# A change to a kernel

A Trainium2 kernel in Tile. Each change is traced through the code before it is run; then its result is given, and at the end why.

## The inputs

From the reference program:

~~~python
kernel_name = 'mk_conv_preact_d4_conv_nhwc256_0eda12'
~~~

The reference program's inputs, by name, type and shape:

~~~text
x: float32 [8, 32, 32, 256]
L0_conv_Wq: float32 [256, 256]
L0_conv_Wk: float32 [256, 256]
L0_conv_Wv: float32 [256, 256]
L0_conv_Wo: float32 [256, 256]
L0_conv_ln_g: float32 [32]
L0_conv_ln_b: float32 [32]
L1_conv_W_up: float32 [1024, 256]
L1_conv_conv_w: float32 [512, 1, 4]
L1_conv_conv_b: float32 [512]
L1_conv_Wq: float32 [128, 4, 4]
L1_conv_Wk: float32 [128, 4, 4]
L1_conv_Wv: float32 [128, 4, 4]
L1_conv_W_i: float32 [8, 1536]
L1_conv_b_i: float32 [8]
L1_conv_W_f: float32 [8, 1536]
L1_conv_b_f: float32 [8]
L1_conv_norm_w: float32 [512]
L1_conv_skip: float32 [512]
L1_conv_W_down: float32 [256, 512]
L2_conv_qkv_w: float32 [768, 256]
L2_conv_qkv_b: float32 [768]
L2_conv_proj_w: float32 [256, 256]
L2_conv_proj_b: float32 [256]
L2_conv_rpb: float32 [8, 13, 13]
L3_conv_w_qkv: float32 [768, 256]
L3_conv_w_qn: float32 [32]
L3_conv_w_kn: float32 [32]
L3_conv_w_wp: float32 [16, 256]
L3_conv_b_wp: float32 [16]
L3_conv_w_on: float32 [256]
L3_conv_w_out: float32 [256, 256]
~~~

## The kernel

This version passes the check below. Parts that the changes do not touch are left out, as marked.

~~~python
import math
import numpy as np
import concourse.bacc as bacc
import concourse.bass as bass
import concourse.tile as tile
from concourse import mybir
from concourse.bass_utils import run_bass_kernel_spmd
F32 = mybir.dt.float32
AF = mybir.ActivationFunctionType
ALU = mybir.AluOpType
AX = mybir.AxisListType
PSUM = bass.MemoryType.PSUM
P = 128
SIDE = 32
L = SIDE * SIDE
C = 256
HEADS = 8
HALF = 512
# ... lines 19 to 21 left out
def shape_constants():
    f = np.float32
    p = np.arange(P)
# ... lines 25 to 27 left out
    ).astype(f)
    same = (p[:, None] // 32 == p[None] // 32).astype(np.float64)
    k["k_hd"] = np.stack([np.eye(P) - same / 32, same / 32], 1).astype(f)
    half = (1.0 / (f(10000.0) ** np.linspace(0.0, 1.0, 16, dtype=f))).astype(f)
    angle = np.repeat(half, 2)[p % 32]
    ang = (np.arange(63, dtype=f)[None] * angle[:, None]).astype(f).astype(np.float64)
    sign = np.where(p % 2 == 0, -1.0, 1.0)[:, None]
    lam = np.log(1.0 - 2.0 ** (-2.0 - 5.0 * np.arange(HEADS) / HEADS))
    i = np.arange(SIDE)
    dist = np.abs(i[:, None] - i[None])
    s = 1.0 / np.sqrt(np.exp(lam[:, None, None] * dist).sum(-1))
    n = (s * 32.0 ** -0.5)[np.arange(8).reshape(2, 4)[:, p // 32]]
    k["k_rot"] = np.concatenate(
        [np.cos(ang), np.sin(ang) * sign, n.transpose(1, 0, 2).reshape(P, 64)], 1
    ).astype(f)
    delta = np.arange(-28, 32)
# ... lines 44 to 47 left out
    k["k_ret"] = m.reshape(HEADS, P, 60 * 32).transpose(1, 0, 2).astype(f)
    head = (p[:, None] // 64 == p[None] // 64).astype(np.float64)
    k["k_l1"] = np.stack(
        [
            np.where(p[:, None] <= p[None], 0.0, MASK_OUT),
            p[:, None] // 4 == p[None] // 4,
            np.eye(P) - head / 64,
        ],
        1,
    ).astype(f)
    two = (p[:, None] // 64 == np.arange(2)[None]).astype(f)
    k["k_l1_sel"] = np.concatenate([two / 64, np.zeros((P, 30))], 1).astype(f)
    idx = near_index()
    k["k_win2"] = np.where(idx >= 0, 0.0, -MASK_OUT).astype(f)
    q, kn = np.arange(64), np.arange(NWIN)
    dr = kn[None] // 14 - (q // 8)[:, None] - 3
    dc = kn[None] % 14 - (q % 8)[:, None] - 3
    ok = (abs(dr) <= 3) & (abs(dc) <= 3)
    r = np.sqrt(dr.astype(f) ** 2 + dc.astype(f) ** 2)
    win = np.stack([np.where(ok, r, 0.0), np.where(ok, 0.0, -MASK_OUT)], 1)
# ... lines 68 to 77 stand in the diff
def _wt(w):
    t = np.asarray(w).T
    return t.reshape(t.shape[0] // P, P, t.shape[1]).transpose(1, 0, 2)
def _cols(v):
    return np.asarray(v).reshape(-1, P).T
def layouts(inputs):
    i = {n: np.asarray(v) for n, v in inputs.items()}
    x = i["x"]
    a = {}
    a["x"] = x.reshape(-1, C).T.reshape(2, P, -1).transpose(1, 0, 2)
    a["l0_w"] = np.stack([_wt(i["L0_conv_W" + n]) for n in "qkvo"], 1)
    a["l0_gb"] = np.stack([i["L0_conv_ln_g"], i["L0_conv_ln_b"]], 1)
    a["l1_up"] = _wt(i["L1_conv_W_up"])
    a["l1_upn"] = i["L1_conv_W_up"][: 4 * P].reshape(4, P, C).transpose(1, 0, 2)
    a["l1_down"] = _wt(i["L1_conv_W_down"])
# ... lines 93 to 113 left out
    a["l2_rpb"] = np.where(idx[:, None] >= 0, rpb[:, idx].transpose(1, 0, 2), 0.0).astype(
# ... lines 115 to 126 left out
class Base:
    def __init__(self, nc, pool, a):
        self.nc = nc
        idg = pool.tile([P, 2, P], F32, name="idg")
        nc.sync.dma_start(idg, a["k_id"])
        self.ident = idg[:, 0, :]
        self.g8 = idg[:, 1, :]
        self.eps5 = pool.tile([P, 1], F32, name="eps5")
        nc.vector.memset(self.eps5, 1e-5)
        self.mhalf = pool.tile([P, 2], F32, name="mhalf")
        nc.vector.memset(self.mhalf, -0.5)
def group_norm(K, x, out, wk, ps_tile):
    nc = K.nc
    st = wk.tile([P, 2, 2, 6], F32, name="gn_st")
    mv = wk.tile([P, 2, 2], F32, name="gn_mv")
    for c in range(2):
        for h, hs in halves():
            nc.vector.bn_stats(st[:, c, h, :], x[:, c, hs])
# ... lines 145 to 148 left out
    ps = ps_tile("gn_ps")
    nc.tensor.matmul(ps[:, 0:2], K.g8, mv[:, :, 0], start=True, stop=True)
# ... lines 151 to 154 left out
    nc.tensor.matmul(ps[:, 2:4], K.g8, q, start=True, stop=True)
    nc.scalar.activation(rs, ps[:, 2:4], AF.Sqrt, bias=K.eps5)
    nc.vector.reciprocal(rs, rs)
    nc.vector.scalar_tensor_tensor(gm, gm, -1.0, rs, ALU.mult, ALU.mult)
    for c in range(2):
        nc.gpsimd.tensor_scalar(
            out(c), x[:, c, :], rs[:, c : c + 1], gm[:, c : c + 1], ALU.mult, ALU.add
        )
def norm_image(K, x, xn, wk, ps):
    nc = K.nc
    st = wk.tile([P, 2, 2, 6], F32, name="gn_st")
    mv = wk.tile([P, 2, 2], F32, name="gn_mv")
    for c in range(2):
        for h, hs in halves():
            nc.vector.bn_stats(st[:, c, h, :], x[:, c, hs])
# ... lines 170 to 173 left out
    nc.tensor.matmul(ps[:, 0:2], K.g8, mv[:, :, 0], start=True, stop=True)
# ... lines 175 to 178 left out
    nc.tensor.matmul(ps[:, 2:4], K.g8, q, start=True, stop=True)
    nc.vector.tensor_scalar(rs, ps[:, 2:4], 1e-5, None, ALU.add)
    nc.gpsimd.tensor_tensor(rs, rs, K.mhalf[:, 0:2], ALU.pow)
    nc.vector.scalar_tensor_tensor(gm, gm, -1.0, rs, ALU.mult, ALU.mult)
    for c in range(2):
        nc.gpsimd.tensor_scalar(
            xn[:, c, :], x[:, c, :], rs[:, c : c + 1], gm[:, c : c + 1], ALU.mult, ALU.add
        )
    return rs, gm
class Fillers:
    def __init__(self):
        self.units = []
        self.last = 0
    def add(self, at, unit):
        self.units.append((at, self.last, unit))
        self.last += 1
# ... lines 195 to 201 left out
def layer0(tc, K, src, dst, n_img, a):
    nc = tc.nc
    with tc.tile_pool(name="l0c", bufs=1) as cp, tc.tile_pool(
        name="l0w", bufs=1
    ) as wk, tc.tile_pool(name="l0p", bufs=1, space=PSUM) as pp:
# ... lines 207 to 211 left out
        ones = cp.tile([P, 32], F32, name="ones32")
        wv = cp.tile([P, 2, C], F32, name="wv")
        def load(b):
            x = wk.tile([P, 2, L], F32, name="x", bufs=3)
            nc.sync.dma_start(x, src[:, :, b * L : (b + 1) * L])
# ... lines 217 to 226 left out
        nc.vector.memset(ones, 1.0)
        wm = cp.tile([P, 2, HEADS], F32, name="wm")
        w2 = w[:, 2].rearrange("p k (h d) -> p k h d", h=HEADS)
        nc.vector.tensor_reduce(wm, w2, AX.X, ALU.add)
        nc.vector.tensor_scalar(wm, wm, 1.0 / 32, None, ALU.mult)
        for k in range(2):
            nc.vector.tensor_sub(
                wv[:, k].rearrange("p (h d) -> p h d", h=HEADS), w2[:, k],
                wm[:, k].unsqueeze(2).to_broadcast([P, HEADS, 32]),
            )
        def pair(name):
            return pp.tile([P, 2, HALF], F32, tag="s", name=name, bufs=3)
# ... lines 239 to 246 left out
        fill = Fillers()
        def norm(b):
            xn[b] = wk.tile([P, 2, L], F32, name="xn")
            group_norm(
                K, x[b], lambda c: xn[b][:, c, :], wk,
                lambda name: pair(name)[:, 0, :],
            )
        def values(b, u):
            if u == 0:
                v[b] = wk.tile([P, 8, C], F32, name="v", bufs=2)
            ps = pair("v_ps")
            for t in range(4):
                tok = slice((4 * u + t) * P, (4 * u + t + 1) * P)
                for kc in range(2):
                    nc.tensor.matmul(
                        flat(ps)[:, t * C : (t + 1) * C], xn[b][:, kc, tok], wv[:, kc],
                        start=kc == 0, stop=kc == 1,
                    )
            nc.scalar.copy(
                v[b][:, 4 * u : 4 * u + 4, :].rearrange("p t c -> p (t c)"), flat(ps)
            )
        def project(b, s, c):
# ... lines 269 to 271 left out
            for h, hs in halves():
                for kc in range(2):
                    nc.tensor.matmul(
                        ps[:, h], w[:, s, kc, c * P : (c + 1) * P], xn[b][:, kc, hs],
# ... lines 276 to 285 left out
            else:
                nc.gpsimd.tensor_add(xc, xc, sh)
                o = 126 + 32 * c
                nc.gpsimd.tensor_mul(
                    v3(d), v3(xc), rot[:, o : o + 32].unsqueeze(2).to_broadcast([P, 32, 32])
                )
        def tail(b, c):
# ... lines 293 to 295 left out
            nc.scalar.activation(d, d, AF.Square, scale=math.sqrt(1e-5))
# ... lines 297 to 299 left out
            def var():
                ps = pair("var_ps")
                for h, hs in halves():
                    nc.tensor.matmul(ps[:, h], hd[:, 1, :], sq[:, hs], start=True, stop=True)
                fac = wk.tile([P, L], F32, name="fac")
                nc.scalar.activation(fac, flat(ps), AF.Ln)
                nc.scalar.activation(fac, fac, AF.Exp, scale=-0.5)
                nc.vector.tensor_mul(fac, flat(m), fac)
                nc.scalar.activation(
                    hT[b][:, c, :], fac, AF.Gelu, bias=gb[:, 1:2], scale=gb[:, 0:1]
                )
            return var
        def output(b, m):
            ps = pair("o_ps")
            for h, hs in halves():
                for kc in range(2):
                    nc.tensor.matmul(
                        ps[:, h], w[:, 3, kc, m * P : (m + 1) * P], hT[b][:, kc, hs],
# ... lines 318 to 322 left out
        def prepare(b, at):
            fill.add(at, lambda: norm(b))
            fill.add(at + 3, lambda: project(b, 1, 0))
            fill.add(at + 5, lambda: project(b, 0, 0))
            fill.add(at + 8, lambda: values(b, 0))
            fill.add(at + 10, lambda: values(b, 1))
            fill.add(at + 18, lambda: project(b, 1, 1))
            fill.add(at + 20, lambda: project(b, 0, 1))
        quads = [
            (b, c, h, kb)
            for b in range(n_img)
# ... lines 334 to 337 left out
        e, ea, acc = {}, {}, {}
# ... lines 339 to 354 left out
        def sums(n):
            b, c, h, kb = quads[n]
            if kb == 0:
                acc["sm"] = pp.tile([P, HALF], F32, tag="sm", name="sm")
            for j in range(4):
                g = slice(32 * j, 32 * j + 32)
                nc.tensor.matmul(
                    acc["sm"][g, :], ones, ea[n, j // 2][:, j % 2, :],
# ... lines 363 to 365 left out
            if kb == 7:
                if h == 0:
                    dn[b, c] = wk.tile([P, 2, HALF], F32, name="dn")
                nc.vector.tensor_scalar(
                    dn[b, c][:, h], acc["sm"], 1.0, 50000.0, ALU.max, ALU.min
                )
                if h == 1:
                    var = tail(b, c)
                    fill.add(n + 6, var)
                    if c == 1:
                        fill.add(n + 11, lambda: output(b, 0))
                        fill.add(n + 12, lambda: output(b, 1))
        def nums(n):
            b, c, h, kb = quads[n]
            if kb == 0:
                acc["num"] = pp.tile([P, HALF], F32, tag="num", name="num")
            for j in range(4):
                g = slice(32 * j, 32 * j + 32)
                vc = slice(c * P + 32 * j, c * P + 32 * j + 32)
                nc.tensor.matmul(
                    acc["num"][g, :], v[b][:, kb, vc], e[n, j // 2][:, j % 2, :],
# ... lines 387 to 389 left out
            if kb == 7:
                if h == 0:
                    nm[b, c] = wk.tile([P, 2, HALF], F32, name="nm", bufs=2)
                nc.scalar.copy(nm[b, c][:, h], acc["num"])
        with tc.manual_schedule(engines={mybir.EngineType.PE}):
# ... lines 395 to 397 left out
            values(0, 0)
            values(0, 1)
            fill.add(2, lambda: project(0, 1, 1))
            fill.add(4, lambda: project(0, 0, 1))
            N = len(quads)
            for n in range(N + 2):
                if n % 32 == 0 and n // 32 + 1 < n_img:
# ... lines 405 to 407 left out
                if n < N:
# ... lines 409 to 411 left out
                if 1 <= n <= N:
                    nums(n - 1)
                fill.emit(n)
            fill.flush()
NCH = 4
DH = 64
def layer1(tc, K, src, dst, n_img, a):
    nc = tc.nc
    NS = 2 * n_img
    GRP = min(4, n_img)
    with tc.tile_pool(name="l1c", bufs=1) as cp, tc.tile_pool(
        name="l1w", bufs=1
    ) as wk, tc.tile_pool(
        name="l1p", bufs=1, space=PSUM
    ) as pp, tc.manual_schedule(
        engines={mybir.EngineType.PE, mybir.EngineType.Activation}
    ):
        def ring(name):
            return pp.tile([P, HALF], F32, tag="m", name=name, bufs=4)
        x, xn, xm, xa, sz, conv = ({} for _ in range(6))
        def load_x(s):
            x[s] = wk.tile([P, 2, HALF], F32, name="x", bufs=4)
            nc.sync.dma_start(x[s], src[:, :, s * HALF : (s + 1) * HALF])
        load_x(0)
        load_x(1)
        def const(name, key):
            t = cp.tile(list(a[key].shape), F32, name=name)
# ... lines 439 to 466 left out
        for c in range(4):
            full = []
            for s in range(3):
                t = wk.tile([P, P], F32, name=f"full{s}")
                nc.vector.tensor_mul(
                    t.rearrange("p (n o) -> p n o", o=4),
                    blk[:, s, c, :].unsqueeze(1).to_broadcast([P, 32, 4]), bm3,
                )
                full.append(t)
            ps = ring("gw_ps")
# ... lines 477 to 484 left out
            ps = ring("bd_ps")
# ... lines 486 to 490 left out
            ps = ring("wv_ps")
# ... lines 492 to 499 left out
        gn = cp.tile([P, n_img, 2, 2], F32, name="gn")
        part = {}
        def norm(b, step):
# ... lines 503 to 511 left out
            elif step == 1:
                mv = part[b]
                q = wk.tile([P, 2], F32, name="gn_q", bufs=2)
                ps = ring("gn_ps")
                nc.tensor.matmul(ps[:, 0:2], K.g8, mv[:, :, 0], start=True, stop=True)
# ... lines 517 to 521 left out
            else:
                ps = ring("gn_ps")
                nc.tensor.matmul(ps[:, 0:2], K.g8, part.pop(b), start=True, stop=True)
                nc.vector.tensor_scalar(rs, ps[:, 0:2], 1e-5, None, ALU.add)
                nc.gpsimd.tensor_tensor(rs, rs, K.mhalf[:, 0:2], ALU.pow)
                nc.vector.scalar_tensor_tensor(gm, gm, -1.0, rs, ALU.mult, ALU.mult)
        def normed(s):
            b = s // 2
            xn[s] = wk.tile([P, 2, HALF], F32, name="xn", bufs=3)
            for c in range(2):
                nc.gpsimd.tensor_scalar(
                    xn[s][:, c], x[s][:, c], gn[:, b, 0, c : c + 1], gn[:, b, 1, c : c + 1],
                    ALU.mult, ALU.add,
# ... lines 535 to 537 left out
        NG = n_img // GRP
# ... lines 539 to 543 left out
        def up(s, m):
            ps = ring("up_ps")
# ... lines 546 to 561 left out
        def convolve(s, c):
            ps = gp.tile([P, HALF], F32, name="cv", bufs=4)
            conv[s, c] = ps
            nc.scalar.activation(
                ps, xm[s][:, c, 0:HALF], AF.Identity,
                bias=par[:, c, 4:5], scale=par[:, c, 0:1],
            )
            for k in range(1, 4):
                nc.vector.scalar_tensor_tensor(
                    ps, xm[s][:, c, k : k + HALF], par[:, c, k : k + 1], ps,
                    ALU.mult, ALU.add,
# ... lines 573 to 583 left out
        def gates(s):
            ps = ring("gate_ps")[:, 0:P]
# ... lines 586 to 596 left out
            b, h = divmod(s, 2)
# ... lines 598 to 607 left out
        def rows_sum(i):
# ... lines 609 to 619 left out
            nc.scalar.activation(sp, f, AF.Abs, bias=gbias[0:NR, 1:2])
            nc.vector.tensor_scalar(f, f, gbias[0:NR, 1:2], 0.0, ALU.add, ALU.min)
            nc.scalar.activation(sp, sp, AF.Exp, scale=-1.0)
            nc.scalar.activation(sp, sp, AF.Ln, bias=epsn[0:NR, 1:2])
            nc.vector.tensor_tensor_scan(lc, f, sp, 0.0, ALU.add, ALU.subtract)
            nc.vector.scalar_tensor_tensor(
                av, av, gbias[0:NR, 0:1], lc, ALU.add, ALU.subtract
# ... lines 627 to 629 left out
            ends = by_chunk(cm[:, 1:])[:, :, P - 1 : P].to_broadcast([NR, 2 * NCH, P])
            starts = by_chunk(cm[:, 0:L])[:, :, 0:1].to_broadcast([NR, 2 * NCH, P])
# ... lines 632 to 634 left out
        def rows_exp(i):
            av, w, r, low, _ = row.pop(i)
            nc.scalar.preload_act_table_set("natural_log_exp_and_others")
            for t in (r, w, low):
                nc.scalar.activation(t, t, AF.Exp)
            nc.sync.dma_start(rowd[i][1], r)
            nc.sync.dma_start(rowd[i][2], low)
            ps = ring("col_ps")[:, 0 : 2 * 2 * NCH * NR].rearrange(
                "p (i t n) -> p i t n", i=2, n=NR
            )
            for j, t in enumerate((av, w)):
                for k in range(2 * NCH):
                    nc.tensor.transpose(
                        ps[:, j, k], t[:, k * P : (k + 1) * P], K.ident[0:NR, 0:NR]
                    )
            nc.vector.tensor_copy(cols[i], ps)
        with tc.tile_pool(name="l1g", bufs=1, space=PSUM) as gp:
# ... lines 652 to 655 left out
            for u in range(4 * NS + 3):
                s, c = divmod(u, 4)
                if s < NS:
# ... lines 659 to 663 left out
                    if s % 2 == 0 and b < n_img and c < 3:
# ... lines 665 to 667 left out
                if u >= 2 and u - 2 < 4 * NS:
                    silu_a(*divmod(u - 2, 4))
# ... lines 670 to 673 left out
                i, k = divmod(u - 8 * GRP, 8 * GRP)
# ... lines 675 to 684 left out
        values = [cp.tile([P, 4, 2, 66], F32, name=f"vt{i}") for i in range(2)]
        for i in range(2):
            nc.gpsimd.memset(states[i], 0.0)
            nc.gpsimd.memset(values[i][:, :, :, DH:], 0.0)
            for p in range(2):
                nc.gpsimd.memset(values[i][:, :, p, DH + p : DH + p + 1], 1.0)
# ... lines 691 to 693 left out
        N = NCH * NS
        def load(s):
            b, h = divmod(s, 2)
# ... lines 697 to 715 left out
        def maxima(n):
            b, t = divmod(n, 2 * NCH)
# ... lines 718 to 721 left out
        def masked(n):
            nc.gpsimd.tensor_sub(
                dt[n], cmask.unsqueeze(1).unsqueeze(1).to_broadcast([P, 4, 2, P]), dt[n]
            )
        def decays(n, cs):
            b, t = divmod(n, 2 * NCH)
            for c in cs:
                for p in range(2):
                    r = 8 * (b % GRP) + 2 * c + p
                    nc.scalar.activation(
                        dt[n][:, c, p], dt[n][:, c, p], AF.Exp,
                        bias=cols[b // GRP][:, 0, t, r : r + 1],
# ... lines 734 to 737 left out
        def queries(n):
            s = n // NCH
            ps = ring("g_ps").rearrange("p (c n) -> p c n", c=4)
# ... lines 741 to 747 left out
        def keys(n):
# ... lines 749 to 751 left out
            ps = ring("xt_ps")
            for c in range(4):
                nc.tensor.transpose(ps[:, c * P : (c + 1) * P], xa[s][:, c, tok(n)], K.ident)
# ... lines 755 to 757 left out
            nc.vector.tensor_mul(
                xaw[n].rearrange("p (c q d) -> p c q d", c=4, q=2),
                ps.rearrange("p (c q d) -> p c q d", c=4, q=2),
                w.unsqueeze(3).to_broadcast([P, 4, 2, DH]),
            )
        def value(n):
            s = n // NCH
            ps = ring("vt_ps")
# ... lines 766 to 770 left out
            nc.scalar.copy(
                values[n % 2][:, :, :, 0:DH],
                ps.rearrange("p (c q d) -> p c q d", c=4, q=2),
            )
        with tc.tile_pool(name="l1s", bufs=1, space=PSUM) as sp_:
# ... lines 776 to 789 left out
            def within(n):
# ... lines 791 to 795 left out
                d, vt = dt.pop(n), values[n % 2]
# ... lines 797 to 838 left out
            def update(n):
# ... lines 840 to 843 left out
                w, vt, new = xaw.pop(n), values[n % 2], states[(n + 1) % 2]
                ps = ring("kv_ps").rearrange("p (c d) -> p c d", c=4)
# ... lines 846 to 861 left out
                e = rb[s][:, :, t * P + P - 1 : t * P + P].to_broadcast([P, 4, 130])
# ... lines 863 to 869 left out
            def spread_rows(s):
                r = nrow[s]
                nc.scalar.activation(
                    r, r, AF.Square, bias=epsn[:, 0:1], scale=math.sqrt(1e-5)
                )
                ps = ring("var_ps")
# ... lines 876 to 881 left out
                nc.scalar.activation(r, r, AF.Exp, scale=-0.5)
            def finish(s, i):
                ps = [ring("bc_ps") for _ in range(2)]
# ... lines 885 to 887 left out
                for j in range(2):
# ... lines 889 to 891 left out
                    nc.vector.scalar_tensor_tensor(
                        h, xa[s][:, c], par[:, c, 5:6], ps[j], ALU.mult, ALU.add
                    )
                    nc.gpsimd.tensor_mul(h, h, sz[s][:, c])
            def down(s, m):
                ps = ring("dn_ps")
# ... lines 898 to 905 left out
            def units(n, k):
                s, t = divmod(n, NCH)
# ... lines 908 to 910 left out
                at = 3 * t + k
                if at == 1:
                    spread_rows(s)
                elif at in (3, 5):
                    finish(s, (at - 3) // 2)
                elif at in (9, 10):
                    down(s, at - 9)
            def prefetch(n):
                s, t = divmod(n, NCH)
# ... lines 920 to 935 left out
            for n in range(N):
# ... lines 937 to 941 left out
                if n + 3 < N:
                    maxima(n + 3)
                if n + 2 < N:
                    masked(n + 2)
                scores(n)
                if n + 1 < N:
                    queries(n + 1)
                units(n, 0)
                if n + 1 < N:
# ... lines 951 to 955 left out
                if n + 1 < N:
# ... lines 957 to 960 left out
            for n in range(N, N + NCH):
# ... lines 962 to 964 left out
class Pair:
    def __init__(self, rows, col, krs, kc, nr, nc, off):
        self.rows, self.col, self.krs, self.kc = rows, col, krs, kc
        self.nr, self.nc, self.nk, self.off = nr, nc, nr * nc, off
        if self.nk <= P:
            self.parts = [(0, nr, self.nk)]
        else:
            n = (nr + 1) // 2
            self.parts = [(0, n, (nr - n) * nc), (nr - n, n, n * nc)]
        self.np = self.parts[0][1] * nc
    def token(self, g):
        return 8 * self.rows[g] * SIDE + 8 * self.col
    def block(self, g):
        return 4 * self.col + self.rows[g]
def near_span(k):
    lo = min(max(8 * k - 3, 0), SIDE - 7)
    return lo, min(8 * k + 4, SIDE - 7) + 7 - lo
def near_pairs():
    pairs, offs, size = [], {}, 0
    for rows in ((0, 3), (1, 2)):
        for col in range(4):
# ... lines 986 to 991 left out
            pairs.append(Pair(rows, col, krs, kc, nr, nc, offs[key]))
    return pairs, size
# ... lines 994 to 999 left out
def near_index():
    pairs, size = near_pairs()
    start = np.clip(np.arange(SIDE) - 3, 0, SIDE - 7)
    idx = np.full((P, size), -1, np.int64)
    for t in pairs:
        for g in range(2):
            q = np.arange(64)
            qi, qj = 8 * t.rows[g] + q // 8, 8 * t.col + q % 8
            kn = np.arange(t.nk)
            ki, kj = t.krs[g] + kn // t.nc, t.kc + kn % t.nc
            dr = ki[None] - start[qi][:, None]
            dc = kj[None] - start[qj][:, None]
            ok = (dr >= 0) & (dr < 7) & (dc >= 0) & (dc < 7)
            at = (ki[None] - qi[:, None] + 6) * 13 + kj[None] - qj[:, None] + 6
            idx[64 * g : 64 * g + 64, t.off : t.off + t.nk] = np.where(ok, at, -1)
    return idx
# ... lines 1016 to 1023 stand in the diff
        self.e, self.mx, self.pts = {}, {}, {}
        self.q, self.k, self.v, self.o = {}, {}, {}, {}
        self.slot, at = {}, 0
        for t in sorted(pairs, key=lambda t: len(t.parts)):
# ... lines 1028 to 1034 stand in the diff
        if n not in self.e:
            self.e[n] = self.wk.tile([P, 4, NWIN], F32, name="e", bufs=self.ebufs)
        return self.e[n]
    def scores(self, n, bias, scale):
        nc = self.nc
        b, c, t = self.groups[n]
        s = [self.pp.tile([P, HALF], F32, tag=f"s{j}", name=f"s{j}") for j in range(4)]
        q, k = self.q[b, c], self.k[b, c]
        for g in range(2):
            for j in range(4):
                ch = slice(32 * j, 32 * j + 32)
                nc.tensor.matmul(
                    grid(s[j][64 * g : 64 * g + 64, : t.nk], t.nc),
                    q[ch, 64 * t.block(g) : 64 * t.block(g) + 64],
                    k[ch, t.krs[g] : t.krs[g] + t.nr, t.kc : t.kc + t.nc],
                    start=True, stop=True,
                )
        e = self.prob(n)
        self.mx[n] = self.wk.tile([P, 4], F32, name="mx", bufs=self.ebufs)
        for j in range(4):
            nc.vector.tensor_tensor_reduce(
                e[:, j, : t.nk], in0=s[j][:, : t.nk], in1=bias(n, j), scale=scale,
                scalar=3.0e38, op0=ALU.add, op1=ALU.min,
                accum_out=self.mx[n][:, j : j + 1],
            )
# ... lines 1060 to 1081 stand in the diff
        w = len(t.parts) * P
        e = self.e.pop(n)
        pts = self.wk.tile([P, 2, HALF], F32, name="pts", bufs=3)
        self.pts[n] = pts
        for i in range(2):
            ps = self.ring("pt")
            for j in range(2):
                for k, (r0, nr, used) in enumerate(t.parts):
                    at = j * w + k * P
                    nc.tensor.transpose(
                        ps[: t.np, at : at + P],
                        e[:, 2 * i + j, r0 * t.nc : (r0 + nr) * t.nc], self.K.ident,
                    )
            copies[i](pts[: t.np, i, : 2 * w], ps[: t.np, : 2 * w])
    def values(self, n):
        nc = self.nc
        b, c, t = self.groups[n]
        np_ = len(t.parts)
# ... lines 1100 to 1129 stand in the diff
                d.tensor, d.offset,
                [d.ap[0], [t.token(1) - t.token(0), 2], [SIDE, 8], [1, 8]],
# ... lines 1132 to 1149 stand in the diff
        for t in pairs:
            src = strip(t.col)
            for g in range(2):
                for r0, nr, used in t.parts:
                    r = t.krs[g] + r0
                    self.nc.tensor.transpose(
                        ps[:w, n * P : n * P + P],
                        src[:, r * t.nc : (r + nr) * t.nc], self.K.ident,
                    )
                    n += 1
        at = self.slot[pairs[0]]
        copy(
            dst[:w, at : at + n, :], ps[:w, : n * P].rearrange("p (s c) -> p s c", c=P)
        )
def layer2(tc, K, src, dst, n_img, a):
    nc = tc.nc
    sc = 32.0**-0.5
    pairs, nbias = near_pairs()
# ... lines 1168 to 1174 stand in the diff
            nc.sync.dma_start(t, src[:, :, b * L : (b + 1) * L])
            return t
        x[0] = load(0, "x")
        w = cp.tile([P, 2, 768], F32, name="wqkv2")
        nc.sync.dma_start(w, a["l2_qkv"])
        par = cp.tile([P, 8], F32, name="par2")
        nc.sync.dma_start(par, a["l2_par"])
        win = cp.tile([P, nbias], F32, name="win2")
        nc.sync.dma_start(win, a["k_win2"])
        bias = cp.tile([P, HEADS, nbias], F32, name="bias2")
        for h in range(HEADS):
            nc.sync.dma_start(bias[:, h], a["l2_rpb"][:, h])
            nc.gpsimd.tensor_sub(bias[:, h], win, bias[:, h])
        wp = cp.tile([P, 2, C], F32, name="wp2")
        nc.sync.dma_start(wp, a["l2_proj"])
        nc.vector.tensor_scalar(par[:, 0:2], par[:, 0:2], -sc, None, ALU.mult)
        def norm(b):
            xn[b] = wk.tile([P, 2, L], F32, name="xn")
            norm_image(K, x.pop(b), xn[b], wk, st.ring("gn_ps"))
        def project(b, s, c, h):
            if h == 0:
# ... lines 1196 to 1199 left out
                elif s == 1:
                    st.k[b, c] = grid(d, SIDE)
                else:
                    vT[b, c] = d
            d = cur[s]
            ps = st.ring("qkv_ps")
# ... lines 1206 to 1212 left out
            if s == 0:
                nc.scalar.activation(
                    d.rearrange("p (c i j) -> p i c j", c=4, j=8)[:, 16 * h : 16 * h + 16],
                    ps.rearrange("p (i c j) -> p i c j", c=4, j=8),
                    AF.Identity, bias=bs, scale=-sc,
# ... lines 1218 to 1220 left out
            if s == 1:
                nc.scalar.activation(d, ps, AF.Identity, bias=bs)
                return
            nc.vector.tensor_scalar(d, ps, bs, None, ALU.add)
            if h == 1:
                t = wk.tile([P, 1600], F32, name="strips")
                strips[b, c] = t
                v = vT.pop((b, c))
                def cols(off, step, n):
                    x = v[:, off : off + 1]
                    return bass.AP(x.tensor, x.offset, [x.ap[0], [step, 2], [SIDE, SIDE], [1, n]])
# ... lines 1232 to 1238 left out
        vunits = [[t for t in pairs if len(t.parts) == 1]]
        vunits += [[t] for t in pairs if len(t.parts) == 2]
        soff = [(0, 352), (704, 448), (1152, 448), (352, 352)]
        def vturn(b, c, u):
            if u == 0:
                st.v[b, c] = wk.tile([P, st.slots, P], F32, name="v", bufs=2)
            def strip(col):
                o, n = soff[col]
                return strips[b, c][:, o : o + n]
            st.value_unit(strip, st.v[b, c], vunits[u], nc.scalar.copy)
        def output(b, m, h):
            if m == 0 and h == 0:
                xr[b] = load(b, "xr")
            hs = slice(h * HALF, (h + 1) * HALF)
            ps = st.ring("pr_ps")
            for kc in range(2):
                nc.tensor.matmul(
                    ps, wp[:, kc, m * P : (m + 1) * P], st.o[b, kc][:, hs],
                    start=kc == 0, stop=kc == 1,
                )
            nc.vector.scalar_tensor_tensor(
                xr[b][:, m, hs], ps, par[:, 6 + m : 7 + m], xr[b][:, m, hs],
                ALU.add, ALU.add,
            )
            if m == 1 and h == 1:
                nc.sync.dma_start(dst[:, :, b * L : (b + 1) * L], xr.pop(b))
        fill = Fillers()
        def prepare(b):
            units = [lambda: norm(b)]
            for c in range(2):
# ... lines 1269 to 1271 left out
                for u in range(len(vunits)):
                    units.append(lambda c=c, u=u: vturn(b, c, u))
            for i, u in enumerate(units):
                fill.add(16 * b - 10 + (i * 17) // len(units), u)
            for i in range(4):
                fill.add(16 * b + 16 + 4 + i, lambda i=i: output(b, i // 2, i % 2))
        N = len(st.groups)
        with tc.manual_schedule(engines={mybir.EngineType.PE}):
            prepare(0)
            fill.emit(-1)
            def front(n):
                b, c, t = st.groups[n]
                if t is pairs[0]:
                    st.o[b, c] = wk.tile([P, L], F32, name="oT", bufs=3)
                st.scores(
                    n, lambda n, j: bias[:, 4 * c + j, t.off : t.off + t.nk], 1.0
                )
            front(0)
            for n in range(N + 2):
                if n % 16 == 0 and n // 16 + 1 < n_img:
                    x[n // 16 + 1] = load(n // 16 + 1, "x")
                    prepare(n // 16 + 1)
                if n + 1 < N:
                    front(n + 1)
                if n < N:
                    st.probs(n)
                fill.emit(n)
                if 1 <= n <= N:
                    st.turn(n - 1, [nc.scalar.copy, nc.vector.tensor_copy])
                if n >= 2:
                    st.values(n - 2)
            fill.flush()
PADW = SIDE + 6
MASK_SCALE = 5000.0
def layer3(tc, K, src, dst, n_img, a):
    nc = tc.nc
    pairs = disc_pairs()
# ... lines 1309 to 1315 stand in the diff
            return t
        x = {0: load(0, "x")}
        w = cp.tile([P, 2, 768 + P], F32, name="wqkv3")
        nc.sync.dma_start(w[:, :, 0:768], a["l3_qkv"])
        nc.vector.memset(w[:, :, 784:], 0.0)
        nc.sync.dma_start(w[:, :, 768:784], a["l3_wp"])
        bwp = cp.tile([P, 16], F32, name="bwp")
        nc.sync.dma_start(bwp, a["l3_bwp"].partition_broadcast(P))
        sel = cp.tile([P, 64], F32, name="sel3")
        nc.sync.dma_start(sel, a["k_sel3"])
        spread = cp.tile([P, 2, P], F32, name="spread")
        nc.sync.dma_start(spread[:, 0], a["k_spread"])
        nc.sync.dma_start(spread[:, 1], a["k_spread"])
        qkn = cp.tile([P, 2, P], F32, name="qkn")
        nc.sync.dma_start(qkn.rearrange("p a b -> p (a b)"), a["l3_qkn"].partition_broadcast(P))
        nc.vector.tensor_mul(qkn[:, 0], qkn[:, 0], qkn[:, 1])
        nc.vector.scalar_tensor_tensor(
            spread[:, 0], qkn[:, 0], -(32.0**-0.5) / MASK_SCALE, spread[:, 0],
            ALU.mult, ALU.mult,
        )
        won = cp.tile([P, 2, P], F32, name="won")
        nc.vector.memset(won, 0.0)
        for h in range(2):
            nc.sync.dma_start(won[32 * h : 32 * h + 1], a["l3_on"].unsqueeze(0))
        wo = cp.tile([P, 2, C], F32, name="wo3")
        nc.sync.dma_start(wo, a["l3_out"])
        win = cp.tile([P, 2, NWIN], F32, name="win3")
# ... lines 1343 to 1361 stand in the diff
            xn[b] = wk.tile([P, 2, L], F32, name="xn")
            xq[b] = wk.tile([P, 2, L], F32, name="xq")
            i = x.pop(b)
            rs, gm = norm_image(K, i, xn[b], wk, st.ring("gn_ps"))
            for c in range(2):
                nc.vector.tensor_scalar(
                    xq[b][:, c].rearrange("p (c i j) -> p c i j", c=4, j=8),
                    i[:, c].rearrange("p (i c j) -> p c i j", c=4, j=8),
                    rs[:, c : c + 1], gm[:, c : c + 1], ALU.mult, ALU.add,
                )
        def dest(b, s, c, h):
            if s == 1:
                return inside(st.k[b, c], h)
            d = (st.q if s == 0 else vT)[b, c][:, h * HALF : (h + 1) * HALF]
            return grid(d, SIDE)
        def project(b, s, c, h):
            if h == 0:
# ... lines 1379 to 1382 left out
                else:
                    vT[b, c] = wk.tile([P, L], F32, name="vT", bufs=4)
            ps = st.ring("qkv_ps")
            src = xq[b] if s == 0 else xn[b]
            for kc in range(2):
                o = s * C + c * P
                nc.tensor.matmul(
                    ps, w[:, kc, o : o + P], src[:, kc, h * HALF : (h + 1) * HALF],
                    start=kc == 0, stop=kc == 1,
                )
            nc.scalar.activation(dest(b, s, c, h), grid(ps, SIDE), AF.Silu)
        def discs(b, u):
            if u == 0:
                disc[b] = wk.tile([P, 8, 16], F32, name="disc", bufs=2)
            ps = st.ring("wp_ps")
# ... lines 1398 to 1405 left out
            nc.vector.tensor_add(
                d, ps.rearrange("p (t g) -> p t g", g=P)[:, :, 0:16],
                bwp.unsqueeze(1).to_broadcast([P, 4, 16]),
            )
            nc.scalar.activation(d, d, AF.Silu)
            nc.scalar.activation(d, d, AF.Tanh, scale=0.5)
            wd, sp = d[:, :, 0:8], d[:, :, 8:16]
            md = math.sqrt(2.0) * 3
            nc.vector.tensor_scalar(wd, wd, md / 2, md / 2 + 0.5, ALU.mult, ALU.add)
            nc.vector.tensor_scalar(sp, sp, 9.5 / 4, 10.5 / 4, ALU.mult, ALU.add)
            nc.vector.scalar_tensor_tensor(wd, wd, -1.0, sp, ALU.mult, ALU.mult)
        def soft(n):
            b, c, t = st.groups[n]
            i = pairs.index(t)
            e = st.prob(n)
            for j in range(4):
                h = 4 * c + j
                nc.scalar.activation(
                    e[:, j], win[:, 0], AF.Tanh,
                    scale=disc[b][:, i, 8 + h : 9 + h], bias=disc[b][:, i, h : h + 1],
                )
            nc.gpsimd.tensor_add(e, e, win[:, 1].unsqueeze(1).to_broadcast([P, 4, NWIN]))
        def root(ps, rows, name):
            r = wk.tile([P, HALF], F32, name=name, bufs=2 if rows == P else 1)
            nc.scalar.preload_act_table_set("natural_log_exp_and_others")
            nc.scalar.activation(r[:rows], ps[:rows], AF.Ln, bias=eps[:rows])
            nc.scalar.activation(r[:rows], r[:rows], AF.Exp, scale=-0.5)
            return r
        def head_ms(b, s):
            ps = st.ring("ms_ps")
            for c in range(2):
                sq = wk.tile([P, L], F32, name="sq", bufs=2)
                for h, hs in halves():
                    d = dest(b, s, c, h)
                    nc.gpsimd.tensor_mul(grid(sq[:, hs], SIDE), d, d)
                    g = slice(32 * (2 * c + h), 32 * (2 * c + h) + 32)
                    nc.tensor.matmul(ps[g], sel[:, 0:32], sq[:, hs], start=True, stop=True)
            fac[b, s] = root(ps, P, "fac")
        def head_scale(b, s, c):
            for h in range(2):
                g = slice(32 * (2 * c + h), 32 * (2 * c + h) + 32)
                ps = st.ring("fac_ps")
                nc.tensor.matmul(ps, spread[g, s], fac[b, s][g], start=True, stop=True)
                d = dest(b, s, c, h)
                nc.vector.tensor_mul(d, d, grid(ps, SIDE))
        def vturn(b, c, u):
            if u == 0:
                st.v[b, c] = wk.tile([P, st.slots, P], F32, name="v", bufs=2)
                v = grid(vT[b, c], SIDE)
                for out, first, step, n in ((3, 0, 21, 11), (532, 5, 8, 14)):
                    i, o = v[:, 0:1, first : first + 1], strips[:, 0:1, 3:4, 0:1]
                    ostep = 3 * 532 - 3 if n == 11 else 532
                    nc.gpsimd.tensor_copy(
                        bass.AP(o.tensor, o.offset + out, [o.ap[0], [ostep, 2], [14, SIDE], [1, n]]),
                        bass.AP(i.tensor, i.offset, [i.ap[0], [step, 2], [SIDE, SIDE], [1, n]]),
                    )
            st.value_unit(
                lambda col: strips[:, col].rearrange("p i j -> p (i j)"),
                st.v[b, c], [pairs[u]], nc.vector.tensor_copy,
            )
        def tail_ms(b):
            ps = st.ring("ms_ps")
            for c in range(2):
                sq = wk.tile([P, L], F32, name="sq", bufs=2)
                nc.gpsimd.tensor_mul(sq, st.o[b, c], st.o[b, c])
                for h, hs in halves():
                    nc.tensor.matmul(
                        ps[32 * h : 32 * h + 32], sel[:, 32:64], sq[:, hs],
                        start=c == 0, stop=c == 1,
                    )
            fac[b, 2] = root(ps, 64, "fac2")
        def tail_scale(b, c):
            for h, hs in halves():
                g = slice(32 * h, 32 * h + 32)
                ps = st.ring("fac_ps")
# ... lines 1481 to 1487 stand in the diff
            hs = slice(h * HALF, (h + 1) * HALF)
            ps = st.ring("out_ps")
            for kc in range(2):
                nc.tensor.matmul(
                    ps, wo[:, kc, m * P : (m + 1) * P], st.o[b, kc][:, hs],
                    start=kc == 0, stop=kc == 1,
# ... lines 1494 to 1501 stand in the diff
        N = len(st.groups)
        at = {"soft": 0, "front": 0}
        def soften(upto):
            while at["soft"] < min(upto, N):
                soft(at["soft"])
                at["soft"] += 1
        def front(upto):
            while at["front"] < min(upto, N):
                n = at["front"]
                soften(n + 1)
                b, c, t = st.groups[n]
                if t is pairs[0]:
                    st.o[b, c] = wk.tile([P, L], F32, name="oT", bufs=4)
                st.scores(n, lambda n, j: st.e[n][:, j], MASK_SCALE)
                at["front"] += 1
        def cluster(b, n):
            units = []
            if b < n_img:
                units += [lambda u=u: discs(b, u) for u in range(2)]
                units += [
                    lambda s=s, c=c, h=h: project(b, s, c, h)
                    for c in range(2) for s in (1, 0, 2) for h in range(2)
                ]
            if b >= 2:
                tail_ms(b - 2)
                for i in range(2):
                    units.insert(4 + 2 * i, lambda i=i: tail_scale(b - 2, i))
                units += [lambda i=i: output(b - 2, i // 2, i % 2) for i in range(4)]
            for i, u in enumerate(units):
                u()
                if i % 3 == 2:
                    front(min(at["front"] + 1, n + 6))
        def after(b, n):
            for s in (1, 0):
                fill.add(n, lambda s=s: head_ms(b, s))
                fill.add(n + 2, lambda s=s: head_scale(b, s, 0))
                fill.add(n + 4, lambda s=s: head_scale(b, s, 1))
            for u in range(8):
                fill.add(n + 1 + u // 2, lambda u=u: vturn(b, 0, u))
                fill.add(16 * b + u // 2, lambda u=u: vturn(b, 1, u))
        with tc.manual_schedule(
            engines={mybir.EngineType.PE, mybir.EngineType.Activation}
        ):
            norm(0)
# ... lines 1546 to 1569 stand in the diff
                        after(b + 1, n + 1)
            fill.flush()
            cluster(n_img + 1, N)
LAYERS = [layer0, layer1, layer2, layer3]
def body(tc, a, out, layers=LAYERS):
    nc = tc.nc
    n_img = a["x"].shape[2] // L
    with tc.tile_pool(name="base", bufs=1) as bp:
        K = Base(nc, bp, a)
        src = a["x"]
        for i, layer in enumerate(layers):
            dst = out
            if i < len(layers) - 1:
                dst = tc.dram_tile(list(a["x"].shape), F32, name=f"x{i + 1}")
            layer(tc, K, src, dst, n_img, a)
            src = dst
def kernel(**inputs):
    arrays = layouts(inputs)
    nc = bacc.Bacc("TRN2", target_bir_lowering=False, num_devices=1)
    aps = {
        n: nc.dram_tensor(n, v.shape, mybir.dt.from_np(v.dtype), kind="ExternalInput").ap()
        for n, v in arrays.items()
    }
    shape = arrays["x"].shape
    out = nc.dram_tensor("out_0_dram", shape, F32, kind="ExternalOutput").ap()
# ... lines 1595 to 1598 left out
    y = y.transpose(1, 0, 2).reshape(C, -1).T.reshape(-1, SIDE, SIDE, C)
    return np.ascontiguousarray(y)
~~~

## The check

Each version is built for the chip and then run in the instruction-level simulator with its race detector on. The run must end, and the outputs must be finite and agree with the reference within bounds. A version can fail by a data race, a semaphore race, a deadlock, NaN or inf, wrong values, a read of memory that it has not written, or a refusal by the build. The simulator fills memory that was never written with NaN and refuses most reads of bytes that still belong to an earlier tile. Tile gives a tile its slot at its first write; tiles of one tag take their slots in the order in which the code first writes them, while other ready work may be reordered; a deadlock over slots is found when the kernel is built. The race detector takes semaphore waits and drains, with what follows from them, as order. Queue order serves between TensorE's matmuls and transposes, except in the row-tile case below; on another engine it does not order a compute instruction's write after an earlier compute instruction's read, whatever the distance. It also counts as data races, when nothing orders them, two engines on one PSUM bank and 32-partition quadrant, reads included; two matmuls from different row tiles of one tiling mode into one bank and quadrant; and two Pool instructions in which different Q7 cores both read or both write the same 16 partitions, the cores being counted from each operand's start partition. A wait on an engine's compute instruction covers its earlier compute instructions. Most reads of SBUF or PSUM bytes last written under another tensor's name are refused, padding included.

## Change 1, to the kernel above

~~~diff
--- before.py
+++ after.py
@@ -68,10 +68,6 @@
     k["k_win3"] = np.tile(win, (2, 1, 1)).astype(f)
     k["k_sel3"] = np.concatenate(
         [(p[:, None] // 32 == np.arange(32)[None]) / 32.0, np.full((P, 32), 1 / 256)], 1
-    ).astype(f)
-    i8 = np.arange(8)[None, :, None]
-    k["k_pick"] = (
-        (p[:, None, None] // 32 == p // 32) & (p[:, None, None] % 32 == 7 - i8)
     ).astype(f)
     k["k_spread"] = (p[:, None] % 32 == p[None] // 32).astype(f)
     return {n: np.ascontiguousarray(v) for n, v in k.items()}
@@ -1016,8 +1012,8 @@
 def grid(t, width):
     return t.rearrange("p (i j) -> p i j", j=width)
 class Stream:
-    def __init__(self, K, wk, pp, pairs, n_img, ebufs, late):
-        self.nc, self.K, self.wk, self.pp, self.late = K.nc, K, wk, pp, late
+    def __init__(self, K, wk, pp, pairs, n_img, ebufs):
+        self.nc, self.K, self.wk, self.pp = K.nc, K, wk, pp
         self.pairs = pairs
         self.groups = [(b, c, t) for b in range(n_img) for c in range(2) for t in pairs]
         self.ebufs = ebufs
@@ -1028,7 +1024,6 @@
             self.slot[t] = at
             at += 2 * len(t.parts)
         self.slots = at
-        self.ones = None
     def ring(self, name):
         return self.pp.tile([P, HALF], F32, tag="m", name=name, bufs=3)
     def prob(self, n):
@@ -1060,22 +1055,15 @@
     def probs(self, n):
         t = self.groups[n][2]
         mx = self.mx.pop(n)
+        su = self.wk.tile([P, 4], F32, name="su", bufs=2)
         for j in range(4):
             e = self.e[n][:, j, : t.nk]
-            if self.late:
-                self.nc.scalar.activation(e, e, AF.Exp, scale=-1.0, bias=mx[:, j : j + 1])
-                continue
-            if j == 0:
-                su = self.wk.tile([P, 4], F32, name="su", bufs=2)
             self.nc.scalar.activation(
                 e, e, AF.Exp, scale=-1.0, bias=mx[:, j : j + 1], accum_out=su[:, j : j + 1]
             )
-        if not self.late:
-            self.nc.vector.reciprocal(su, su)
-            e = self.e[n][:, :, : t.nk]
-            self.nc.gpsimd.tensor_mul(
-                e, e, su.unsqueeze(2).to_broadcast([P, 4, t.nk])
-            )
+        self.nc.vector.reciprocal(su, su)
+        e = self.e[n][:, :, : t.nk]
+        self.nc.gpsimd.tensor_mul(e, e, su.unsqueeze(2).to_broadcast([P, 4, t.nk]))
     def turn(self, n, copies):
         nc = self.nc
         t = self.groups[n][2]
@@ -1100,30 +1088,19 @@
         w = np_ * P
         pts = self.pts.pop(n)
         v, at = self.v[b, c], self.slot[t]
-        i = self.pairs.index(t)
-        if i == 0 or not self.late:
-            self.acc = self.pp.tile([P, HALF], F32, tag="o", name="o")
-        o = self.acc
-        for g in range(3 if self.late else 2):
+        o = self.pp.tile([P, HALF], F32, tag="o", name="o")
+        for g in range(2):
             for k in range(np_):
                 used = t.parts[k][2]
                 for j in range(4):
                     p0 = (j % 2) * w + k * P
-                    if g < 2:
-                        lhs = v[:used, at + np_ * g + k, 32 * j : 32 * j + 32]
-                    else:
-                        lhs = self.ones[:used, : 8 - i if i else 32]
                     nc.tensor.matmul(
-                        o[32 * j : 32 * j + lhs.shape[1], g * P : g * P + P],
-                        lhs, pts[:used, j // 2, p0 : p0 + P],
+                        o[32 * j : 32 * j + 32, g * P : g * P + P],
+                        v[:used, at + np_ * g + k, 32 * j : 32 * j + 32],
+                        pts[:used, j // 2, p0 : p0 + P],
                         start=k == 0, stop=k == np_ - 1,
                     )
         src = o[:, 0:384].rearrange("p (g x) -> p g x", x=192)[:, :, 0:64]
-        if self.late:
-            nc.vector.tensor_copy(
-                self.o[b, c][:, i * P : i * P + P].rearrange("p (g x) -> p g x", g=2), src
-            )
-            return
         d = self.o[b, c][:, t.token(0) : t.token(0) + 1]
         nc.vector.tensor_copy(
             bass.AP(
@@ -1132,18 +1109,6 @@
             ),
             src.rearrange("p g (i j) -> p g i j", j=8),
         )
-    def divide(self, b, c, u):
-        if u == 0:
-            self.rc = self.wk.tile([P, P], F32, name="rc", bufs=2)
-            self.nc.vector.reciprocal(self.rc, self.acc[:, 256:384])
-        ps = self.ring("rc_ps")
-        for i in range(4):
-            self.nc.tensor.matmul(
-                ps[:, i * P : i * P + P], self.pick[:, 4 * u + i, :], self.rc,
-                start=True, stop=True,
-            )
-        d = self.o[b, c][:, u * HALF : (u + 1) * HALF]
-        self.nc.vector.tensor_mul(d, d, ps)
     def value_unit(self, strip, dst, pairs, copy):
         ps = self.ring("vt")
         n, w = 0, pairs[0].np
@@ -1168,7 +1133,7 @@
     with tc.tile_pool(name="l2c", bufs=1) as cp, tc.tile_pool(
         name="l2w", bufs=1
     ) as wk, tc.tile_pool(name="l2p", bufs=1, space=PSUM) as pp:
-        st = Stream(K, wk, pp, pairs, n_img, 4, False)
+        st = Stream(K, wk, pp, pairs, n_img, 4)
         x, xr, xn, vT = {}, {}, {}, {}
         def load(b, name):
             t = wk.tile([P, 2, L], F32, name=name, bufs=2)
@@ -1309,7 +1274,7 @@
     with tc.tile_pool(name="l3c", bufs=1) as cp, tc.tile_pool(
         name="l3w", bufs=1
     ) as wk, tc.tile_pool(name="l3p", bufs=1, space=PSUM) as pp:
-        st = Stream(K, wk, pp, pairs, n_img, 7, True)
+        st = Stream(K, wk, pp, pairs, n_img, 8)
         def load(b, name):
             t = wk.tile([P, 2, L], F32, name=name)
             nc.sync.dma_start(t, src[:, :, b * L : (b + 1) * L])
@@ -1343,19 +1308,11 @@
         nc.sync.dma_start(win, a["k_win3"])
         eps = cp.tile([P, 1], F32, name="eps6")
         nc.vector.memset(eps, 1e-6)
-        st.ones = cp.tile([P, 32], F32, name="ones3")
-        nc.vector.memset(st.ones, 1.0)
-        st.pick = cp.tile([P, 8, P], F32, name="pick")
-        nc.sync.dma_start(st.pick, a["k_pick"])
         kpad = [cp.tile([P, PADW, PADW], F32, name=f"kp{i}") for i in range(3)]
         strips = cp.tile([P, 4, PADW, 14], F32, name="strips")
         for t in kpad + [strips]:
             nc.gpsimd.memset(t, 0.0)
         xn, xq, vT, disc, xr, fac = {}, {}, {}, {}, {}, {}
-        def blocks(t):
-            return t.rearrange("p (c i j) -> p c i j", i=SIDE, j=8)
-        def natural(t, h):
-            return t.rearrange("p (i c j) -> p c i j", c=4, j=8)[:, 2 * h : 2 * h + 2]
         def inside(t, h):
             return t[:, 3 + 16 * h : 19 + 16 * h, 3 : 3 + SIDE]
         def norm(b):
@@ -1481,7 +1438,7 @@
                 nc.tensor.matmul(ps, won[g, c], fac[b, 2][g], start=True, stop=True)
                 d = st.o[b, c][:, hs]
                 nc.vector.tensor_mul(d, d, ps)
-                nc.gpsimd.tensor_add(blocks(d), blocks(d), natural(vT[b, c], h))
+                nc.gpsimd.tensor_add(d, d, vT[b, c][:, hs])
         def output(b, m, h):
             if m == 0 and h == 0:
                 xr[b] = load(b, "xr")
@@ -1494,8 +1451,8 @@
                 )
             y = wk.tile([P, HALF], F32, name="y", bufs=2)
             nc.scalar.activation(y, ps, AF.Silu)
-            d = natural(xr[b][:, m], h)
-            nc.gpsimd.tensor_add(d, d, blocks(y))
+            d = xr[b][:, m, hs]
+            nc.gpsimd.tensor_add(d, d, y)
             if m == 1 and h == 1:
                 nc.sync.dma_start(dst[:, :, b * L : (b + 1) * L], xr.pop(b))
         fill = Fillers()
@@ -1546,24 +1503,20 @@
             cluster(0, -100)
             after(0, -10)
             fill.emit(-1)
-            for n in range(N + 1):
+            for n in range(N + 2):
                 b, i = divmod(n, 16)
                 if i == 0 and b + 1 < n_img:
                     x[b + 1] = load(b + 1, "x")
                     fill.add(n + 4, lambda b=b: norm(b + 1))
-                if i % 8 == 0 and n:
-                    done = divmod(n // 8 - 1, 2)
-                    for u in range(2):
-                        fill.add(n + 1 + u, lambda d=done, u=u: st.divide(*d, u))
                 front(n + 3)
                 if n < N:
                     st.probs(n)
                 soften(n + 4)
                 fill.emit(n)
-                if n < N:
-                    st.turn(n, [nc.vector.tensor_copy, nc.vector.tensor_copy])
-                if n >= 1:
-                    st.values(n - 1)
+                if 1 <= n <= N:
+                    st.turn(n - 1, [nc.vector.tensor_copy, nc.vector.tensor_copy])
+                if n >= 2:
+                    st.values(n - 2)
                 if i == 7 and (b + 1 < n_img or b >= 1):
                     cluster(b + 1, n)
                     if b + 1 < n_img:
~~~

### Trace

1. The diff in order.
 - `shape_constants`: `k_pick` goes; `k_spread` stays.
 - `Stream.__init__`: `late` and `ones` go.
 - `probs`: layer 3 now takes `su` (tag "su", bufs=2) through `accum_out`, a Vector reciprocal and a Pool multiply on `e`.
 - `values`: two `g` passes instead of three; PSUM tag "o" is allocated per group; output goes to `self.o` in natural token order.
 - `divide`: removed, with its "m" ring use.
 - `layer3`: `ebufs` 7 to 8; `ones3`, `pick`, `blocks` and `natural` removed; `tail_scale` and `output` add natural halves.
 - Loop: `range(N + 2)`, `turn(n - 1)`, `values(n - 2)`; the divide fillers go. The `after` schedule and v's bufs=2 are untouched.

2. Is the normalisation still right? The old sum was `ones` against the transposed `e` over every `used` row. A layer 3 window has nk = 14*14 = 196 and parts (0,7,98), (7,7,98), with no overlap. `accum_out` sums the same 196 exponentials. The minimum `mx` makes the largest exponential 1, so the sum is at least 1 and the reciprocal is finite. All four `su` columns are written before the reciprocal. The values agree.

3. Does the output layout agree? Queries sit at `64 * t.block(g)` in column-block order. The new destination starts at `token(g)` = 8*rows*32 + 8*col and walks 8 rows of step 32 by 8 columns. `vT` is stored natural through `grid(d, SIDE)`, and `xr` is natural. `tail_ms`, `tail_scale` and `output` all use the same `hs` halves, so both additions match token for token.

4. Is any part of bank "o" read unwritten? The groups write columns 0:128 and 128:256. The view takes 0:64 and 192:256, all written. Columns 256:384 only bound the rearrange. Each group's copy precedes the next group's first matmul through the single slot, and the banks remain 4 + 3 + 1 = 8. This closes.

5. Does ring "e" hold? `soften(n + 4)` writes at most e[n+3] in trip n, needing e[n-5], turned in trip n-4. The cluster reaches at most e[n+5], needing e[n-3], turned in trip n-2. Eight slots suffice. At the last trips, n=N gives `turn(N-1)` and n=N+1 gives `values(N-1)`, before `cluster(n_img + 1, N)`. `oT` with four slots is also enough: o[b+1,0] is first written in trip 16b+18, after the trip 16b+7 cluster reads o[b-1,0].

6. Does ring "v" still fit its filler times? v[0,0], v[0,1], v[1,0] and v[1,1] share two slots, so v[1,1] needs the slot of v[0,1]. The last reader of v[0,1] is `values(15)`. It used to be issued at the end of trip 16 and is now at the end of trip 17. The fillers are `fill.add(16 * b + u // 2, lambda u=u: vturn(b, 1, u))`: for b=1, u=0,1 are due at 16 and u=2,3 at 17.

7. When does `emit(n)` run units due at n? Its body is left out, but the passing code decides it. `divide` reads `self.acc` when called, and its u=0 unit is due at n+1. In trip n+1, after `fill.emit(n+1)`, the old `values(n)` with i=0 replaced `self.acc`. Had due units waited one trip more, the reciprocal would have read the next group's accumulator. So units due at n run in `emit(n)`. Nor can `emit` be capped at one or two: `fill.emit(-1)` must issue image 0's c=0 head scaling, from `after(0, -10)`, before the first `front`.

8. How did the old schedule survive trip 16? Under `emit(16)`, PE transposes vt0 and vt1 into two of the three "m" banks. Their Vector copies target v[1,1] and cannot start before `values(15)`. `turn(16)` uses the third bank for pt0. That copy goes to `pts`, is independent, and may pass the blocked copies because Vector is not manual. pt1 takes the freed bank, then `values(15)` runs on PE. The slot comes free and everything drains before vt2. The arrangement was tight but had an exit.

9. The same trips in the new code:
 - Trip 16: `emit(16)` fills two "m" banks with vt0 and vt1; their copies wait for v[0,1] to be released. `turn(15)` passes twice through the third bank. The trip then ends in `values(14)`, which does not release v[0,1], because group 15 still reads it.
 - Trip 17: `front(20)` uses only the s0..s3 banks. `emit(17)` issues `vturn(1, 1, 2)` and `vturn(1, 1, 3)`. vt2 takes the third "m" bank, and its copy also targets v[1,1]. vt3 finds no bank. `turn(16)` and `values(15)` stand behind vt3.

10. Can PE step over vt3? The block is under `manual_schedule` with PE and Activation, so PE keeps code order. vt3's transposes need a bank held by vt0, vt1 or vt2. Those wait for Vector copies, which wait for v[0,1]'s slot, which waits for `values(15)`, later on PE. No other "v" slot helps: the other holds v[1,0], needed by groups 16 to 23. Free choice among released slots does not open the cycle, since none is released.

11. Does the c=0 half suffer as well? v[1,0] replaces v[0,0], last read by `values(7)`, now in trip 9. `emit(9)` holds vt0 and vt1, `turn(8)` passes through the third bank, then `values(7)` runs before `emit(10)`. That half closes. Layer 2 also uses `values(n - 2)`, but its c=1 value units have 27 units' spacing: the first is i=20, due at 16b-10+12 = 16b+2, just after `values(16b-1)` in trip 16b+1. Its schedule has room.

12. Weighing: arithmetic, layout, PSUM contents and the e ring hold. What stands out is the cycle between tag "m" (3 banks), tag "v" (2 slots) and PE order at trip 17, once there is a second image, which the multi-image clusters indicate. It should appear on every schedule as a slot deadlock during the build, before any value is computed. The remaining doubt is the unprinted `emit` body.

Verdict before the run: it deadlocks (chance of passing: 12 in 100).

### Result

The version deadlocked.

~~~text
DeadlockException: Deadlock detected!
Tile xr_27471 (needed by I-27472, InstDMACopy from kernel.py::1280) is waiting for a slot of tag 'xr' (without tag= or offset=, a tile's tag is its name) of pool 'l3w' (bufs=1); all of that tag's slots are held by xr_26169.
Tile x_26727 (needed by I-26728, InstDMACopy from kernel.py::1280) is waiting for a slot of tag 'x' (without tag= or offset=, a tile's tag is its name) of pool 'l3w' (bufs=1); all of that tag's slots are held by x_25425.
Tile v_25457 (needed by I-25465, InstTensorCopy from kernel.py::1126) is waiting for a slot of tag 'v' (without tag= or offset=, a tile's tag is its name) of pool 'l3w' (bufs=2); all of that tag's slots are held by v_24260, v_24969.
Tile vt_25539 (needed by I-25540, InstMatmult from kernel.py::1120) is waiting for a slot of tag 'm' of pool 'l3p' (bufs=3); all of that tag's slots are held by vt_25460, vt_25466, vt_25533.
If the tiles on a line above must be live at the same time, raise bufs= for their tag or give some of them another tag.
  line 1548, in kernel: with tile.TileContext(nc) as tc:
~~~

## Trying a fix

Steps 9 and 10 found it: v_25457 is v[1,1], the holders v_24260 and v_24969 are v[0,1] and v[1,0]. Banks vt_25460, vt_25466, vt_25533 hold units 0 to 2; vt_25539 is unit 3. The c=1 turns need the one-trip delay that `values` received.

~~~diff
--- before.py
+++ after.py
@@ -1496,5 +1496,5 @@
             for u in range(8):
                 fill.add(n + 1 + u // 2, lambda u=u: vturn(b, 0, u))
-                fill.add(16 * b + u // 2, lambda u=u: vturn(b, 1, u))
+                fill.add(16 * b + 1 + u // 2, lambda u=u: vturn(b, 1, u))
         with tc.manual_schedule(
             engines={mybir.EngineType.PE, mybir.EngineType.Activation}
~~~

Trip 17 now holds only vt0 and vt1; `turn(16)` passes through the third bank and `values(15)` frees v[0,1] before trip 18 asks for more. The last turn is due at 16b+4, well before `values(16b+8)` in trip 16b+10. The c=0 turns already have this spacing. No tile grows. The `xr` and `x` waits look like consequences of the stalled PE order; a hidden later fault or the unprinted `emit` body is the remaining risk. Chance of passing: 88 in 100.

The patched version passed the check.

The pass confirms that one trip of delay on the c=1 turns breaks the cycle; the patched version was not run on a chip. The patch cures the fault, adds no ordering edge and keeps the whole change. It gives up one trip of lead: the last turn is due at 16b+4 instead of 16b+3. More slots for tag "v" would be another place, if SBUF has room. That `x` and `xr` were only stalled behind the cycle fits the pass.

## Why change 1 failed

The deciding rule combines two slot counts in the code, `bufs=3` for tag "m" and `bufs=2` for tag "v", with the TensorE code order that `manual_schedule` holds: once every staging tile is held by a refill that waits for the old reader, no further one can be asked for ahead of that reader. Before the change `values(15)` closed trip 16, when only two refill units had taken banks, so the third bank was left for `turn(16)` and PE could reach `values(15)`.

On a chip. The build stops while the instructions are being ordered, so no program exists and nothing reaches a chip.

The trace in hindsight. The forecast was right. Steps 9 and 10 decided it and hold. Step 7 inferred the left-out `emit` body from the old divide order, and both runs fit that inference. Step 11's count of 27 layer 2 units rests partly on left-out lines. Its finding that the c=0 half closes is borne out by the patched version, which leaves those turns alone. Steps 2 to 4, on values and layout, are borne out too, since that code is kept.

To carry over. When a consumer in a software-pipelined loop moves one trip later, recount each filler that refills the ring it releases: while the refill's staging tiles wait for the last old reader, nothing ahead of that reader in the held engine order, the refill or another user of the staging ring, may need a slot beyond those left.
